# A change to a kernel

A Trainium2 kernel in Tile. Each change is traced through the code before it is run; then its result is given, and at the end why.

## The kernel

This version passes the check below. Lines that stand in the diff are not repeated here, as marked.

~~~python
# ... lines 1 to 4 stand in the diff
from concourse import mybir
# ... lines 6 to 18 stand in the diff
    tc: tile.TileContext,
    x: bass.AP,
# ... lines 21 to 27 stand in the diff
    nc = tc.nc
    B, L, D = x.shape
    NF = ffn_w.shape[0]
    C = D // P
# ... lines 32 to 313 stand in the diff
    import concourse.bacc as bacc
    from concourse.bass_utils import run_bass_kernel_spmd
    given = {k.removeprefix("L0_cond_"): np.asarray(a) for k, a in inputs.items()}
    x = given["x"]
    D = x.shape[2]
# ... lines 319 to 336 stand in the diff
        ),
    }
    arrays = {f"in_{k}": np.ascontiguousarray(a) for k, a in arrays.items()}
    nc = bacc.Bacc("TRN2", target_bir_lowering=False, num_devices=1)
    args = [
        nc.dram_tensor(k, a.shape, mybir.dt.from_np(a.dtype), kind="ExternalInput").ap() for k, a in arrays.items()
    ]
    args.append(nc.dram_tensor("out", x.shape, F32, kind="ExternalOutput").ap())
    with tile.TileContext(nc) as tc:
        tile_cond_transformer_block(tc, *args)
    return run_bass_kernel_spmd(nc, [arrays], core_ids=[0]).results[0]["out"]
~~~

## The check

Each version is built for the chip and then run in the instruction-level simulator with its race detector on. The run must end, and the outputs must be finite and agree with the reference within bounds. A version can fail by a data race, a semaphore race, a deadlock, NaN or inf, wrong values, a read of memory that it has not written, or a refusal by the build. The simulator fills memory that was never written with NaN and refuses most reads of bytes that still belong to an earlier tile. Tile gives a tile its slot at its first write; tiles of one tag take their slots in the order in which the code first writes them, while other ready work may be reordered; a deadlock over slots is found when the kernel is built.

## Change 1, to the kernel above

~~~diff
--- before.py
+++ after.py
@@ -1,4 +1,5 @@
 import math
+from collections import deque
 from contextlib import ExitStack
 import concourse.bass as bass
 import concourse.tile as tile
@@ -6,13 +7,19 @@
 from concourse.masks import make_identity
 from concourse._compat import with_exitstack
 F32 = mybir.dt.float32
+F32R = mybir.dt.float32r
+I32 = mybir.dt.int32
 AF = mybir.ActivationFunctionType
 ALU = mybir.AluOpType
 AX = mybir.AxisListType
 PSUM = bass.MemoryType.PSUM
+DRAM = bass.MemoryType.DRAM
 P = 128
 EPS = 1e-6
 N_HEADS = 16
+NB = 512
+def raw(ap):
+    return ap.bitcast(F32)
 @with_exitstack
 def tile_cond_transformer_block(
     ctx: ExitStack,
@@ -21,7 +28,8 @@
     cond_t: bass.AP,
     mod_w: bass.AP,
     mod_b: bass.AP,
-    attn_w: bass.AP,
+    qk_w: bass.AP,
+    vo_w: bass.AP,
     ffn_w: bass.AP,
     out: bass.AP,
 ):
@@ -32,282 +40,478 @@
     DH = D // N_HEADS
     HG = P // DH
     T = L // P
+    NH = L // NB
+    TB = NB // P
     NT = B * T
-    NB = 512
-    NH = L // NB
     SCALE = 1.0 / math.sqrt(DH)
+    KROWS = 3 * DH
     const = ctx.enter_context(tc.tile_pool(name="const", bufs=1))
-    xpool = ctx.enter_context(tc.tile_pool(name="xpool", bufs=1))
+    dram = ctx.enter_context(tc.tile_pool(name="dram", bufs=1, space=DRAM))
     ident = const.tile([P, P], F32, tag="ident", name="ident")
     make_identity(nc, ident)
-    eps = const.tile([P, 1], F32, tag="eps", name="eps")
-    nc.vector.memset(eps, EPS)
-    ssq = const.tile([P, 2, NT], F32, tag="ssq", name="ssq")
-    inv = const.tile([P, 2, NT], F32, tag="inv", name="inv")
+    ones = const.tile([P, DH], F32, tag="ones", name="ones")
+    nc.vector.memset(ones, 1.0)
     mod = const.tile([P, 4 * C, B], F32, tag="mod", name="mod")
-    xs = [xpool.tile([P, D], F32, tag=f"x{t}", name=f"x{t}") for t in range(NT)]
+    def dram_tile(shape, name: str):
+        return dram.tile(shape, F32, tag=name, name=name)
+    x1_d = [dram_tile([P, D], f"x1d{t}") for t in range(NT)]
+    ffn_d = [dram_tile([P, 2, 3 * D], f"ffnd{f}") for f in range(NF)]
     def x_rows(ap: bass.AP, t: int):
         return ap[t // T, (t % T) * P : (t % T + 1) * P, :]
-    def square_sum(norm: int, t: int, scratch):
-        nc.scalar.activation(scratch, xs[t], AF.Square, accum_out=ssq[:, norm, t : t + 1])
-    def inverse_rms(norm: int, b: int):
-        cols = inv[:, norm, b * T : (b + 1) * T]
-        nc.scalar.activation(cols, ssq[:, norm, b * T : (b + 1) * T], AF.Sqrt, bias=eps, scale=1.0 / D)
-        nc.vector.reciprocal(cols, cols)
-    def normed(norm: int, t: int, sb, ps, dst, col: int):
+    def split(hi, lo, src, eng=None):
+        nc.scalar.copy(hi, src)
+        (eng or nc.vector).tensor_tensor(lo, src, raw(hi), ALU.subtract)
+    def inverse_rms(sb, ssq, name: str):
+        n = ssq.shape[1]
+        v, r, w = (sb.tile([P, n], F32, tag=f"rs{k}", name=f"{name}_{k}", bufs=2) for k in range(3))
+        nc.vector.tensor_scalar(v, ssq, 1.0 / D, EPS, ALU.mult, ALU.add)
+        half = w.bitcast(I32)
+        nc.vector.tensor_scalar(half, v.bitcast(I32), 1, None, ALU.logical_shift_right)
+        nc.vector.tensor_scalar(r.bitcast(I32), half, -1.0, float(0x5F3759DF), ALU.mult, ALU.add)
+        for _ in range(4):
+            nc.vector.tensor_tensor(w, r, r, ALU.mult)
+            nc.vector.tensor_tensor(w, w, v, ALU.mult)
+            nc.vector.tensor_scalar(w, w, -0.5, 1.5, ALU.mult, ALU.add)
+            nc.vector.tensor_tensor(r, r, w, ALU.mult)
+        return r
+    def normed(sb, ps, norm: int, t: int, xt, inv, yh, yl, col: int):
         b = t // T
         xn = sb.tile([P, D], F32, tag="xn", name=f"xn{norm}_{t}", bufs=2)
-        nc.vector.tensor_scalar_mul(xn, xs[t], inv[:, norm, t : t + 1])
+        nc.vector.tensor_scalar_mul(xn, xt, inv)
         pt = ps.tile([P, NB], F32, tag="w", name=f"pn{norm}_{t}")
         for c in range(C):
             nc.tensor.transpose(pt[:, c * P : (c + 1) * P], xn[:, c * P : (c + 1) * P], ident)
+        y = sb.tile([P, C, P], F32, tag="y32", name=f"y{norm}_{t}", bufs=2)
         for c in range(C):
             nc.vector.tensor_scalar(
-                dst[:, c, col : col + P],
+                y[:, c, :],
                 pt[:, c * P : (c + 1) * P],
                 mod[:, 2 * norm * C + c, b : b + 1],
                 mod[:, (2 * norm + 1) * C + c, b : b + 1],
                 ALU.mult,
                 ALU.add,
             )
+        split(yh[:, :, col : col + P], yl[:, :, col : col + P], y)
+    def three(out_ap, wh, wl, mh, ml, first: bool, last: bool):
+        nc.tensor.matmul(out_ap, wl, mh, start=first, stop=False)
+        nc.tensor.matmul(out_ap, wh, ml, start=False, stop=False)
+        nc.tensor.matmul(out_ap, wh, mh, start=False, stop=last)
     with ExitStack() as phase:
-        wpool = phase.enter_context(tc.tile_pool(name="wpool", bufs=1))
         sb = phase.enter_context(tc.tile_pool(name="sb", bufs=2))
-        ps = phase.enter_context(tc.tile_pool(name="ps", bufs=3, space=PSUM))
-        ps_sc = phase.enter_context(tc.tile_pool(name="ps_sc", bufs=2, space=PSUM))
+        ps = phase.enter_context(tc.tile_pool(name="ps", bufs=2, space=PSUM))
+        ps_st = phase.enter_context(tc.tile_pool(name="ps_st", bufs=3, space=PSUM))
+        ps_s = phase.enter_context(tc.tile_pool(name="ps_s", bufs=2, space=PSUM))
         ps_av = phase.enter_context(tc.tile_pool(name="ps_av", bufs=1, space=PSUM))
-        wq, wk, wv, wo = (wpool.tile([P, C, D], F32, tag=f"w{i}", name=f"w{i}") for i in range(4))
-        condT = const.tile([P, B], F32, tag="condT", name="condT")
-        modw = sb.tile([P, 4 * D], F32, tag="v", name="modw", bufs=1)
-        modb = const.tile([P, 4 * C], F32, tag="modb", name="modb")
+        kst = [sb.tile([P, HG, L], F32R, tag=f"kst{i}", name=f"kst{i}", bufs=1) for i in range(2)]
+        for k in kst:
+            nc.gpsimd.memset(raw(k[KROWS : KROWS + 1]), 1.0)
+        qk_d, o_d, v_d = {}, {}, {}
+        for b in range(B):
+            for h in range(NH):
+                o_d[b, h] = dram_tile([P, C, 2, NB], f"od{b}_{h}")
+                for hg in range(C):
+                    for which in range(2):
+                        qk_d[b, hg, which, h] = dram_tile([2, DH, HG, NB], f"qkd{b}_{hg}_{which}_{h}")
+            v_d[b] = dram_tile([P, T, D], f"vd{b}")
+        wqk_d = {(i, hg): dram_tile([P, 2 * D], f"wqkd{i}_{hg}") for i in range(2) for hg in range(C)}
+        wvo_d = {i: dram_tile([P, 2, C * D], f"wvod{i}") for i in range(2)}
+        condT = sb.tile([P, B], F32, tag="condT", name="condT", bufs=1)
+        modw = sb.tile([P, 4 * D], F32, tag="wvo", name="modw", bufs=1)
+        modb = sb.tile([P, 4 * C], F32, tag="modb", name="modb", bufs=1)
         nc.scalar.dma_start(out=condT, in_=cond_t)
         nc.scalar.dma_start(out=modb, in_=mod_b)
         nc.scalar.dma_start(out=modw, in_=mod_w)
-        for t in range(T):
-            nc.sync.dma_start(out=xs[t], in_=x_rows(x, t))
-        for i, w in ((2, wv), (0, wq), (1, wk), (3, wo)):
-            nc.scalar.dma_start(out=w, in_=attn_w[i])
-        for t in range(T, NT):
-            nc.sync.dma_start(out=xs[t], in_=x_rows(x, t))
         pm = ps.tile([P, 4 * C, B], F32, tag="w", name="pm")
         for j in range(4 * C):
             nc.tensor.matmul(pm[:, j, :], modw[:, j * P : (j + 1) * P], condT, start=True, stop=True)
         nc.vector.tensor_tensor(mod, pm, modb.unsqueeze(2).to_broadcast([P, 4 * C, B]), ALU.add)
-        yT, v, qk, oT = {}, {}, {}, {}
-        def norm1_stat(b: int, t: int):
-            scratch = sb.tile([P, D], F32, tag="xn", name=f"sq1_{b}_{t}", bufs=2)
-            square_sum(0, b * T + t, scratch)
-        def norm1_tile(b: int, t: int):
-            if t == 0:
-                yT[b] = sb.tile([P, C, L], F32, tag="yT", name=f"yT{b}", bufs=1)
-            normed(0, b * T + t, sb, ps, yT[b], t * P)
-        def project_qk(b: int, hg: int, which: int, half: int):
-            if (which, half) == (0, 0):
-                qk[b, hg] = sb.tile([P, 2, L], F32, tag="qk", name=f"qk{b}_{hg}", bufs=2)
-            w = (wq, wk)[which]
-            pp = ps.tile([P, NB], F32, tag="w", name=f"pqk{b}_{hg}_{which}_{half}")
-            for c in range(C):
+        made = set()
+        stored = set()
+        def weights_qk(i: int, hg: int, name: str):
+            wt = sb.tile([P, 2, C, P], F32R, tag="wqk", name=f"wqk{name}", bufs=3)
+            flat = wt.rearrange("p s c m -> p (s c m)")
+            if (i, hg) in made:
+                nc.sync.dma_start(out=raw(flat), in_=wqk_d[i, hg])
+            else:
+                made.add((i, hg))
+                st = sb.tile([P, D], F32, tag="stage", name=f"st{name}", bufs=2)
+                nc.sync.dma_start(out=st, in_=qk_w[i, hg])
+                split(flat[:, :D], flat[:, D:], st)
+                nc.sync.dma_start(out=wqk_d[i, hg], in_=raw(flat))
+            return wt
+        held = {}
+        def weights_vo(i: int, name: str):
+            if held.get("i") == i:
+                return held["wt"]
+            wt = sb.tile([P, 2, C, D], F32R, tag="wvo", name=f"wvo{name}", bufs=1)
+            flat = wt.rearrange("p s c m -> p s (c m)")
+            if i in made:
+                nc.sync.dma_start(out=raw(flat), in_=wvo_d[i])
+            else:
+                made.add(i)
+                for c in range(C):
+                    st = sb.tile([P, D], F32, tag="stage", name=f"st{name}_{c}", bufs=2)
+                    nc.sync.dma_start(out=st, in_=vo_w[i, c])
+                    split(wt[:, 0, c], wt[:, 1, c], st)
+                nc.sync.dma_start(out=wvo_d[i], in_=raw(flat))
+            held.update(i=i, wt=wt)
+            return wt
+        yT = {}
+        def norm_block(b: int, h: int):
+            xt, inv = {}, {}
+            def stat():
+                ssq = sb.tile([P, TB], F32, tag="ssq", name=f"ssq1_{b}_{h}")
+                for i in range(TB):
+                    t = b * T + h * TB + i
+                    xt[i] = sb.tile([P, D], F32, tag="xt", name=f"xt{t}", bufs=TB)
+                    nc.sync.dma_start(out=xt[i], in_=x_rows(x, t))
+                    scr = sb.tile([P, D], F32, tag="xn", name=f"sq1_{t}", bufs=2)
+                    nc.scalar.activation(scr, xt[i], AF.Square, accum_out=ssq[:, i : i + 1])
+                inv[0] = inverse_rms(sb, ssq, f"ir1_{b}_{h}")
+            def one(i: int):
+                if i == 0:
+                    yT[b, h] = sb.tile([P, 2, C, NB], F32R, tag="yT", name=f"yT{b}_{h}", bufs=2)
+                y = yT[b, h]
+                normed(sb, ps, 0, b * T + h * TB + i, xt[i], inv[0][:, i : i + 1], y[:, 0], y[:, 1], i * P)
+            return [stat] + [lambda i=i: one(i) for i in range(TB)]
+        def project_qk(b: int, hg: int, which: int, h: int, shared):
+            got = {}
+            def half(k: int):
+                if k == 0:
+                    if which not in shared:
+                        shared[which] = weights_qk(which, hg, f"{b}_{hg}_{which}_{h}")
+                    got["pp"] = ps.tile([P, NB], F32, tag="w", name=f"pqk{b}_{hg}_{which}_{h}")
+                pp, wt, y = got["pp"], shared[which], yT[b, h]
+                for c in (2 * k, 2 * k + 1):
+                    three(pp, wt[:, 0, c], wt[:, 1, c], y[:, 0, c], y[:, 1, c], c == 0, c == C - 1)
+                if k == 1:
+                    e = sb.tile([P, 2, NB], F32R, tag="qke", name=f"qke{b}_{hg}_{which}_{h}")
+                    scale = 1.0 if which else SCALE
+                    nc.scalar.mul(e[:, 0], pp, scale)
+                    nc.vector.scalar_tensor_tensor(e[:, 1], pp, scale, raw(e[:, 0]), ALU.mult, ALU.subtract)
+                    for j in range(HG):
+                        nc.sync.dma_start(
+                            out=qk_d[b, hg, which, h][:, :, j, :].rearrange("s p n -> p s n"),
+                            in_=raw(e[j * DH : (j + 1) * DH]),
+                        )
+                    if h == NH - 1:
+                        stored.add((b, hg, which))
+            return [lambda: half(0), lambda: half(1)]
+        def project_v(b: int, t: int):
+            got = {}
+            def half(k: int):
+                if k == 0:
+                    got["w"] = weights_vo(0, f"v{b}_{t}")
+                    got["pp"] = ps.tile([P, NB], F32, tag="w", name=f"pv{b}_{t}")
+                pp, wt, y = got["pp"], got["w"], yT[b, t // TB]
+                cols = slice(t % TB * P, (t % TB + 1) * P)
+                for c in (2 * k, 2 * k + 1):
+                    three(pp, y[:, 0, c, cols], y[:, 1, c, cols], wt[:, 0, c], wt[:, 1, c], c == 0, c == C - 1)
+                if k == 1:
+                    ve = sb.tile([P, D], F32, tag="ve", name=f"ve{b}_{t}", bufs=1)
+                    nc.scalar.copy(ve, pp)
+                    nc.sync.dma_start(out=v_d[b][:, t, :], in_=ve)
+            return [lambda: half(0), lambda: half(1)]
+        def project_out(b: int, t: int):
+            got = {}
+            def half(k: int):
+                if k == 0:
+                    got["w"] = weights_vo(1, f"o{b}_{t}")
+                    got["o"] = sb.tile([P, C, 2, P], F32R, tag="ot", name=f"ot{b}_{t}")
+                    cols = slice(t % TB * P, (t % TB + 1) * P)
+                    nc.sync.dma_start(
+                        out=raw(got["o"]).rearrange("p c s n -> p (c s) n"),
+                        in_=o_d[b, t // TB][:, :, :, cols].rearrange("p c s n -> p (c s) n"),
+                    )
+                    got["x"] = sb.tile([P, D], F32, tag="xo", name=f"xo{b}_{t}")
+                    nc.sync.dma_start(out=got["x"], in_=x_rows(x, b * T + t))
+                    got["pp"] = ps.tile([P, NB], F32, tag="w", name=f"po{b}_{t}")
+                pp, wt, o = got["pp"], got["w"], got["o"]
+                for c in (2 * k, 2 * k + 1):
+                    three(pp, o[:, c, 0], o[:, c, 1], wt[:, 0, c], wt[:, 1, c], c == 0, c == C - 1)
+                if k == 1:
+                    nc.vector.tensor_tensor(got["x"], pp, got["x"], ALU.add)
+                    nc.sync.dma_start(out=x1_d[b * T + t], in_=got["x"])
+            return [lambda: half(0), lambda: half(1)]
+        def split_ffn(f: int, a: int):
+            st = sb.tile([P, D], F32, tag="stage", name=f"fst{f}_{a}", bufs=2)
+            nc.sync.dma_start(out=st, in_=ffn_w[f, :, a * D : (a + 1) * D])
+            e = sb.tile([P, 2, D], F32R, tag="fse", name=f"fse{f}_{a}", bufs=1)
+            split(e[:, 0], e[:, 1], st)
+            nc.sync.dma_start(out=ffn_d[f][:, :, a * D : (a + 1) * D], in_=raw(e))
+        units = [(b, hg, h) for b in range(B) for hg in range(C) for h in range(NH)]
+        NU = len(units)
+        qst, vt = {}, {}
+        def load_k(b: int, hg: int):
+            assert (b, hg, 1) in stored
+            k = kst[(b * C + hg) % 2]
+            for h in range(NH):
+                cols = slice(h * NB, (h + 1) * NB)
+                src = qk_d[b, hg, 1, h].rearrange("s p j n -> (s p) j n")
+                nc.sync.dma_start(out=raw(k[0:DH, :, cols]), in_=src[0:DH])
+                nc.sync.dma_start(out=raw(k[DH:KROWS, :, cols]), in_=src)
+        def load_v(b: int, hg: int):
+            vt[b, hg] = sb.tile([P, T, P], F32, tag="vt", name=f"vt{b}_{hg}")
+            nc.sync.dma_start(out=vt[b, hg], in_=v_d[b][:, :, hg * P : (hg + 1) * P])
+        def load_q(u: int):
+            b, hg, h = units[u]
+            q = sb.tile([P, HG, NB], F32R, tag="qst", name=f"qst{u}", bufs=2)
+            assert (b, hg, 0) in stored
+            src = qk_d[b, hg, 0, h].rearrange("s p j n -> (s p) j n")
+            nc.sync.dma_start(out=raw(q[0 : 2 * DH]), in_=src)
+            nc.sync.dma_start(out=raw(q[2 * DH : KROWS]), in_=src[0:DH])
+            qst[u] = q
+        nmax = {}
+        def max_pass(u: int, n: int):
+            b, hg, _ = units[u]
+            if n == 0:
+                nmax[u] = sb.tile([P, 2, HG * TB], F32, tag="nmax", name=f"nmax{u}")
+            half, j, qt = n % NH, n // NH // TB, n // NH % TB
+            s = ps_s.tile([P, NB], F32, tag="s", name=f"s{u}_{n}")
+            nc.tensor.matmul(
+                s,
+                qst[u][0:KROWS, j, qt * P : (qt + 1) * P],
+                kst[(b * C + hg) % 2][0:KROWS, j, half * NB : (half + 1) * NB],
+                start=True,
+                stop=True,
+            )
+            nc.vector.tensor_reduce(nmax[u][:, half, n // NH : n // NH + 1], s, AX.X, ALU.max, negate=True)
+        NM = HG * TB * NH
+        def max_rows(u: int):
+            nm = sb.tile([P, HG * TB], F32, tag="nm", name=f"nm{u}")
+            nc.vector.tensor_tensor(nm, nmax[u][:, 0], nmax[u][:, 1], ALU.min)
+            pm = ps.tile([P, P], F32, tag="w", name=f"pm{u}")
+            nc.tensor.transpose(pm[0 : HG * TB], nm, ident)
+            row = sb.tile([HG * TB, P], F32R, tag="row", name=f"row{u}")
+            nc.scalar.copy(row, pm[0 : HG * TB])
+            rm = dram_tile([1, HG * NB], f"rm{u}")
+            nc.sync.dma_start(out=rm.rearrange("o (p n) -> (o p) n", n=P), in_=raw(row))
+            nc.sync.dma_start(out=raw(qst[u][KROWS : KROWS + 1]).rearrange("o j n -> o (j n)"), in_=rm)
+        probs, accs, avs = {}, {}, {}
+        def weights(u: int, k: int, j: int):
+            b, hg, _ = units[u]
+            if j == 0:
+                probs[u, k] = sb.tile([P, HG, NB], F32, tag="prob", name=f"prob{u}_{k}", bufs=3)
+            st = ps_st.tile([P, NB], F32, tag="st", name=f"st{u}_{k}_{j}")
+            nc.tensor.matmul(
+                st,
+                kst[(b * C + hg) % 2][0 : KROWS + 1, j, k * P : (k + 1) * P],
+                qst[u][0 : KROWS + 1, j, :],
+                start=True,
+                stop=True,
+            )
+            nc.scalar.activation(probs[u, k][:, j], st, AF.Exp)
+        def weighted(u: int, k: int):
+            b, hg, h = units[u]
+            if k == 0:
+                avs[u] = ps_av.tile([P, NB], F32, tag="av", name=f"av{u}")
+            for j in range(HG):
                 nc.tensor.matmul(
-                    pp,
-                    w[:, c, hg * P : (hg + 1) * P],
-                    yT[b][:, c, half * NB : (half + 1) * NB],
-                    start=(c == 0),
-                    stop=(c == C - 1),
+                    avs[u][j * DH : (j + 1) * DH],
+                    vt[b, hg][:, k, j * DH : (j + 1) * DH],
+                    probs[u, k][:, j],
+                    start=(k == 0),
+                    stop=(k == T - 1),
                 )
-            dst = qk[b, hg][:, which, half * NB : (half + 1) * NB]
-            if which == 0:
-                nc.vector.tensor_scalar_mul(dst, pp, SCALE)
-            else:
-                nc.scalar.copy(dst, pp)
-        def project_v(b: int):
-            v[b] = sb.tile([P, T, D], F32, tag="v", name=f"v{b}", bufs=1)
-            for t in range(T):
-                pp = ps.tile([P, NB], F32, tag="w", name=f"pv{b}_{t}")
-                for c in range(C):
-                    nc.tensor.matmul(
-                        pp, yT[b][:, c, t * P : (t + 1) * P], wv[:, c, :], start=(c == 0), stop=(c == C - 1)
-                    )
-                if t % 2:
-                    nc.scalar.copy(v[b][:, t, :], pp)
-                else:
-                    nc.vector.tensor_copy(v[b][:, t, :], pp)
-        def project_out(b: int, t: int):
-            pp = ps.tile([P, NB], F32, tag="w", name=f"po{b}_{t}")
-            for c in range(C):
-                nc.tensor.matmul(
-                    pp, oT[b, c][:, t * P : (t + 1) * P], wo[:, c, :], start=(c == 0), stop=(c == C - 1)
+            if k == 1:
+                accs[u] = sb.tile([P, HG, NB], F32, tag="acc", name=f"acc{u}", bufs=1)
+                nc.gpsimd.tensor_tensor(accs[u], probs[u, 0], probs[u, 1], ALU.add)
+            elif k > 1:
+                nc.gpsimd.tensor_tensor(accs[u], accs[u], probs[u, k], ALU.add)
+            if k == T - 1:
+                a = sb.tile([P, NB], F32, tag="avs", name=f"avs{u}", bufs=1)
+                nc.scalar.copy(a, avs[u])
+                avs[u] = a
+        def normalize(u: int):
+            b, hg, h = units[u]
+            pp = ps.tile([P, NB], F32, tag="w", name=f"psum{u}")
+            for j in range(HG):
+                nc.tensor.matmul(pp[j * DH : (j + 1) * DH], ones, accs[u][:, j], start=True, stop=True)
+            sums = sb.tile([P, NB], F32, tag="sums", name=f"sums{u}", bufs=1)
+            nc.scalar.copy(sums, pp)
+            few = sb.tile([P, NB // DH], F32, tag="few", name=f"few{u}")
+            sd = dram_tile([HG, NB], f"sd{u}")
+            for j in range(HG):
+                nc.sync.dma_start(out=sd[j : j + 1], in_=sums[j * DH : j * DH + 1])
+            nc.sync.dma_start(out=few, in_=sd.rearrange("j (p f) -> (j p) f", p=DH))
+            nc.vector.reciprocal(few, few)
+            rd = dram_tile([P, NB // DH], f"rd{u}")
+            nc.sync.dma_start(out=rd, in_=few)
+            recb = sb.tile([P, NB], F32, tag="recb", name=f"recb{u}", bufs=1)
+            for j in range(HG):
+                nc.sync.dma_start(
+                    out=recb[j * DH : (j + 1) * DH],
+                    in_=rd[j * DH : (j + 1) * DH].rearrange("(o p) f -> o (p f)", o=1).to_broadcast([DH, NB]),
                 )
-            xt = xs[b * T + t]
-            nc.vector.tensor_tensor(xt, pp, xt, ALU.add)
-            scratch = sb.tile([P, D], F32, tag="xn", name=f"sq2_{b}_{t}", bufs=2)
-            square_sum(1, b * T + t, scratch)
-        live = {}
-        def scores(b: int, hg: int, qt: int, pair: int):
-            if pair == 0:
-                sums = sb.tile([P, HG], F32, tag="sums", name=f"sums{b}_{hg}_{qt}", bufs=3)
-                live[b, hg, qt] = (sums, {}, {})
-            sums, probs, _ = live[b, hg, qt]
-            heads = (2 * pair, 2 * pair + 1)
-            sc = {j: ps_sc.tile([P, L], F32, tag="sc", name=f"sc{b}_{hg}_{qt}_{j}") for j in heads}
-            for half in range(NH):
-                for j in heads:
-                    rows = slice(j * DH, (j + 1) * DH)
-                    nc.tensor.matmul(
-                        sc[j][:, half * NB : (half + 1) * NB],
-                        qk[b, hg][rows, 0, qt * P : (qt + 1) * P],
-                        qk[b, hg][rows, 1, half * NB : (half + 1) * NB],
-                        start=True,
-                        stop=True,
-                    )
-            for j in heads:
-                nmax = sb.tile([P, 1], F32, tag="nmax", name=f"nmax{b}_{hg}_{qt}_{j}", bufs=4)
-                nc.vector.tensor_reduce(nmax, sc[j], AX.X, ALU.max, negate=True)
-                probs[j] = sb.tile([P, L], F32, tag="prob", name=f"prob{b}_{hg}_{qt}_{j}", bufs=4)
-                nc.scalar.activation(probs[j], sc[j], AF.Exp, bias=nmax, accum_out=sums[:, j : j + 1])
-        def transposes(b: int, hg: int, qt: int, pair: int):
-            _, probs, probsT = live[b, hg, qt]
-            for j in (2 * pair, 2 * pair + 1):
-                probsT[j] = sb.tile([P, L], F32, tag="probT", name=f"probT{b}_{hg}_{qt}_{j}", bufs=6)
-                for half in range(NH):
-                    pt = ps.tile([P, NB], F32, tag="w", name=f"pt{b}_{hg}_{qt}_{j}_{half}")
-                    for k in range(NB // P):
-                        col = half * NB + k * P
-                        nc.tensor.transpose(pt[:, k * P : (k + 1) * P], probs[j][:, col : col + P], ident)
-                    dst = probsT[j][:, half * NB : (half + 1) * NB]
-                    if half:
-                        nc.scalar.copy(dst, pt)
-                    else:
-                        nc.vector.tensor_copy(dst, pt)
-        def weighted_sum(b: int, hg: int, qt: int):
-            sums, _, probsT = live.pop((b, hg, qt))
-            rec = sb.tile([P, HG], F32, tag="rec", name=f"rec{b}_{hg}_{qt}")
-            nc.vector.reciprocal(rec, sums)
-            recb = sb.tile([P, HG, DH], F32, tag="recb", name=f"recb{b}_{hg}_{qt}")
-            nc.vector.tensor_copy(recb, rec.unsqueeze(2).to_broadcast([P, HG, DH]))
-            av = ps_av.tile([P, P], F32, tag="av", name=f"av{b}_{hg}_{qt}")
+            o = avs[u]
+            nc.vector.tensor_tensor(o, o, recb, ALU.mult)
+            e = sb.tile([P, 2, NB], F32R, tag="oe", name=f"oe{u}", bufs=1)
+            split(e[:, 0], e[:, 1], o)
+            nc.sync.dma_start(out=o_d[b, h][:, hg], in_=raw(e))
+        queue = deque()
+        def enqueue(pieces):
+            queue.extend(pieces)
+        def queue_qk(b: int, hgs, hs):
+            for hg in hgs:
+                shared = {}
+                for which in (1, 0):
+                    for h in hs:
+                        enqueue(project_qk(b, hg, which, h, shared))
+        def queue_batch(b: int):
+            for h in range(NH):
+                enqueue(norm_block(b, h))
+                queue_qk(b, range(C), [h])
+                for i in range(TB):
+                    enqueue(project_v(b, h * TB + i))
+        def drain():
+            while queue:
+                queue.popleft()()
+        for h in range(NH):
+            enqueue(norm_block(0, h))
+        queue_qk(0, [0], range(NH))
+        for t in range(T):
+            enqueue(project_v(0, t))
+        drain()
+        queue_qk(0, range(1, C), range(NH))
+        queue_batch(1)
+        def max_steps(u: int):
+            for n in range(NM):
+                yield n
+        load_k(0, 0)
+        load_v(0, 0)
+        load_q(0)
+        for n in range(NM):
+            max_pass(0, n)
+        max_rows(0)
+        load_q(1)
+        late = deque()
+        chunks = deque((f, a) for f in range(NF) for a in range(3))
+        for u, (b, hg, h) in enumerate(units):
+            if (hg, h) == (0, 0) and 0 < b < B - 1:
+                queue_batch(b + 1)
             for k in range(T):
+                todo = NM // T if u + 1 < NU else 0
                 for j in range(HG):
-                    head = hg * HG + j
-                    nc.tensor.matmul(
-                        av[j * DH : (j + 1) * DH, :],
-                        v[b][:, k, head * DH : (head + 1) * DH],
-                        probsT[j][:, k * P : (k + 1) * P],
-                        start=(k == 0),
-                        stop=(k == T - 1),
-                    )
-            pr = ps.tile([P, P], F32, tag="w", name=f"pr{b}_{hg}_{qt}")
-            nc.tensor.transpose(pr, recb.rearrange("p h d -> p (h d)"), ident)
-            recT = sb.tile([P, P], F32, tag="recT", name=f"recT{b}_{hg}_{qt}")
-            nc.scalar.copy(recT, pr)
-            if qt == 0:
-                oT[b, hg] = sb.tile([P, L], F32, tag=f"oT{hg}", name=f"oT{b}_{hg}", bufs=1)
-            nc.vector.tensor_tensor(oT[b, hg][:, qt * P : (qt + 1) * P], av, recT, ALU.mult)
-        def ahead(b: int, hg: int, n: int):
-            if hg == C - 2 and b + 1 < B and n % 2:
-                norm1_stat(b + 1, n // 2)
-            if hg < C - 1:
-                if n % 4 == 2:
-                    project_qk(b, hg + 1, n // 8, n // 4 % 2)
-            elif b + 1 < B:
-                if n == 0:
-                    inverse_rms(0, b + 1)
-                if n < T:
-                    norm1_tile(b + 1, n)
-                elif n % 2:
-                    project_qk(b + 1, 0, (n - T) // 4, (n - T) // 2 % 2)
-        def finish(b: int, hg: int, qt: int, pair: int):
-            transposes(b, hg, qt, pair)
-            if pair == 0:
-                return
-            weighted_sum(b, hg, qt)
-            if hg == C - 1:
-                project_out(b, qt)
-                if qt == T - 1:
-                    inverse_rms(1, b)
-                    if b + 1 < B:
-                        project_v(b + 1)
-        for t in range(T):
-            norm1_stat(0, t)
-        inverse_rms(0, 0)
-        for t in range(T):
-            norm1_tile(0, t)
-        project_v(0)
-        for which in range(2):
-            for half in range(NH):
-                project_qk(0, 0, which, half)
-        before = None
-        for b in range(B):
-            for hg in range(C):
-                for n in range(2 * T):
-                    step = (b, hg, n // 2, n % 2)
-                    scores(*step)
-                    ahead(b, hg, n)
-                    if before is not None:
-                        finish(*before)
-                    before = step
-        finish(*before)
+                    weights(u, k, j)
+                    for n in range(k * todo + j * todo // HG, k * todo + (j + 1) * todo // HG):
+                        max_pass(u + 1, n)
+                    if j == 1:
+                        if k:
+                            weighted(u, k - 1)
+                        elif u:
+                            weighted(u - 1, T - 1)
+                            normalize(u - 1)
+                            pb, phg, ph = units[u - 1]
+                            if phg == C - 1:
+                                for i in range(TB):
+                                    late.append(project_out(pb, ph * TB + i))
+                steps_left = (C - hg) * NH * T - (h * T + k)
+                rate = -(-len(queue) // steps_left) if queue else 0
+                for _ in range(rate):
+                    queue.popleft()()
+                if not queue and late:
+                    for _ in range(1):
+                        if not queue and late:
+                            enqueue(late.popleft())
+                        queue.popleft()()
+                if b > 0 and chunks and k % 2 == 0:
+                    split_ffn(*chunks.popleft())
+                if k == T - 1:
+                    if h == 0 and b * C + hg + 1 < B * C:
+                        load_k((b * C + hg + 1) // C, (b * C + hg + 1) % C)
+                    if h == 1 and b * C + hg + 1 < B * C:
+                        load_v((b * C + hg + 1) // C, (b * C + hg + 1) % C)
+                    if u + 1 < NU:
+                        max_rows(u + 1)
+                    if u + 2 < NU:
+                        load_q(u + 2)
+            if h == NH - 1 and hg == C - 1:
+                drain()
+        weighted(NU - 1, T - 1)
+        normalize(NU - 1)
+        for i in range(TB):
+            late.append(project_out(B - 1, (NH - 1) * TB + i))
+        while late:
+            enqueue(late.popleft())
+        drain()
+        while chunks:
+            split_ffn(*chunks.popleft())
     with ExitStack() as phase:
         fpool = phase.enter_context(tc.tile_pool(name="fpool", bufs=1))
         sb = phase.enter_context(tc.tile_pool(name="sb2", bufs=2))
         ps = phase.enter_context(tc.tile_pool(name="ps2", bufs=4, space=PSUM))
         ps_acc = phase.enter_context(tc.tile_pool(name="ps_acc", bufs=1, space=PSUM))
-        fw = []
-        for f in range(NF):
-            w = fpool.tile([P, 3, D], F32, tag=f"f{f}", name=f"f{f}")
-            nc.sync.dma_start(out=w.rearrange("p a d -> p (a d)"), in_=ffn_w[f])
-            fw.append(w)
-        TB = NB // P
-        y2T, twice = {}, {}
+        fh = {}
+        def load_lo(n: int, f: int):
+            if n == 0:
+                fh[f] = fpool.tile([P, 3, D], F32R, tag=f"fh{f}", name=f"fh{f}")
+                nc.sync.dma_start(out=raw(fh[f]).rearrange("p a d -> p (a d)"), in_=ffn_d[f][:, 0])
+            lo = sb.tile([P, 3, D], F32R, tag="fl", name=f"fl{n}_{f}", bufs=3)
+            nc.sync.dma_start(out=raw(lo).rearrange("p a d -> p (a d)"), in_=ffn_d[f][:, 1])
+            return lo
+        y2T, twice, x1t, inv2 = {}, {}, {}, {}
+        def norm2_stat(n: int):
+            ssq = sb.tile([P, TB], F32, tag="ssq", name=f"ssq2_{n}")
+            for i in range(TB):
+                t = n * TB + i
+                x1t[t] = sb.tile([P, D], F32, tag="x1", name=f"x1_{t}", bufs=TB)
+                nc.sync.dma_start(out=x1t[t], in_=x1_d[t])
+                xr = sb.tile([P, D], F32, tag="xr", name=f"xr{t}", bufs=2 * TB)
+                nc.sync.dma_start(out=xr, in_=x_rows(x, t))
+                scr = sb.tile([P, D], F32, tag="xn", name=f"sq2_{t}", bufs=2)
+                nc.scalar.activation(scr, x1t[t], AF.Square, accum_out=ssq[:, i : i + 1])
+                nc.gpsimd.tensor_tensor(xr, xr, x1t[t], ALU.add)
+                twice[t] = xr
+            inv2[n] = inverse_rms(sb, ssq, f"ir2_{n}")
         def norm2_tile(n: int, i: int):
             t = n * TB + i
             if i == 0:
-                y2T[n] = sb.tile([P, C, NB], F32, tag="y2T", name=f"y2T{n}")
-            normed(1, t, sb, ps, y2T[n], i * P)
-            xr = sb.tile([P, D], F32, tag="xr", name=f"xr{t}", bufs=TB + 1)
-            nc.scalar.dma_start(out=xr, in_=x_rows(x, t))
-            nc.gpsimd.tensor_tensor(xr, xr, xs[t], ALU.add)
-            twice[t] = xr
+                y2T[n] = sb.tile([P, 2, C, NB], F32R, tag="y2T", name=f"y2T{n}")
+            y = y2T[n]
+            normed(sb, ps, 1, t, x1t.pop(t), inv2[n][:, i : i + 1], y[:, 0], y[:, 1], i * P)
         def hidden(n: int, f: int):
+            lo = load_lo(n, f)
             parts = []
+            y = y2T[n]
             for a in range(2):
                 pp = ps.tile([P, NB], F32, tag="w", name=f"ph{n}_{f}_{a}")
                 for c in range(C):
-                    nc.tensor.matmul(
-                        pp,
-                        fw[f][:, a, c * P : (c + 1) * P],
-                        y2T[n][:, c, :],
-                        start=(c == 0),
-                        stop=(c == C - 1),
-                    )
+                    cols = slice(c * P, (c + 1) * P)
+                    three(pp, fh[f][:, a, cols], lo[:, a, cols], y[:, 0, c], y[:, 1, c], c == 0, c == C - 1)
                 parts.append(pp)
             gate, hid = parts
             h = sb.tile([P, NB], F32, tag="h", name=f"h{n}_{f}")
             nc.scalar.activation(h, gate, AF.Sigmoid)
             nc.vector.tensor_tensor(h, gate, h, ALU.mult)
             nc.vector.tensor_tensor(h, hid, h, ALU.mult)
-            return h
-        def accumulate(n: int, f: int, h, acc):
+            e = sb.tile([P, 2, NB], F32R, tag="he", name=f"he{n}_{f}")
+            split(e[:, 0], e[:, 1], h, nc.gpsimd)
+            return e, lo
+        def accumulate(n: int, f: int, e, lo, acc):
             for i in range(TB):
-                nc.tensor.matmul(
-                    acc[i], h[:, i * P : (i + 1) * P], fw[f][:, 2, :], start=(f == 0), stop=(f == NF - 1)
-                )
+                cols = slice(i * P, (i + 1) * P)
+                three(acc[i], e[:, 0, cols], e[:, 1, cols], fh[f][:, 2], lo[:, 2], f == 0, f == NF - 1)
                 if f == NF - 1:
                     t = n * TB + i
                     res = twice.pop(t)
                     nc.vector.tensor_tensor(res, acc[i], res, ALU.add)
                     nc.sync.dma_start(out=x_rows(out, t), in_=res)
+        norm2_stat(0)
         for i in range(TB):
             norm2_tile(0, i)
         before = None
         for n in range(NT // TB):
             acc = [ps_acc.tile([P, D], F32, tag=f"acc{i}", name=f"acc{n}_{i}") for i in range(TB)]
             for f in range(NF):
-                h = hidden(n, f)
+                e, lo = hidden(n, f)
                 if before is not None:
                     accumulate(*before)
-                before = (n, f, h, acc)
-                if (n + 1) * TB < NT and f % 3 == 2 and f // 3 < TB:
-                    norm2_tile(n + 1, f // 3)
+                before = (n, f, e, lo, acc)
+                if (n + 1) * TB < NT:
+                    if f == 1:
+                        norm2_stat(n + 1)
+                    if f % 3 == 2 and f // 3 < TB:
+                        norm2_tile(n + 1, f // 3)
         accumulate(*before)
 def kernel(**inputs):
     import numpy as np
@@ -319,18 +523,19 @@
     C = D // P
     NF = given["gate_w"].shape[0] // P
     norms = ("g1", "b1", "g2", "b2")
-    def blocks(w):
-        return w.reshape(NF, P, C, P).transpose(0, 3, 2, 1).reshape(NF, P, D)
+    def blocks(w, n):
+        return w.reshape(n, P, C, P).transpose(0, 3, 2, 1).reshape(n, P, D)
     arrays = {
         "x": x,
         "cond_t": given["cond_256"].T,
         "mod_w": np.concatenate([given[f"{n}w"].T for n in norms], axis=1),
         "mod_b": np.concatenate([given[f"{n}b"].reshape(C, P) for n in norms], axis=0).T,
-        "attn_w": np.stack([given[w].reshape(D, C, P).transpose(2, 1, 0) for w in ("Wq", "Wk", "Wv", "Wo")]),
+        "qk_w": np.stack([blocks(given[w], C) for w in ("Wq", "Wk")]),
+        "vo_w": np.stack([given[w].T.reshape(C, P, D) for w in ("Wv", "Wo")]),
         "ffn_w": np.concatenate(
             [
-                blocks(given["gate_w"]),
-                blocks(given["hid_w"]),
+                blocks(given["gate_w"], NF),
+                blocks(given["hid_w"], NF),
                 given["out_w"].reshape(D, NF, P).transpose(1, 2, 0),
             ],
             axis=2,
~~~

### Trace

1. The diff, hunk by hunk.
- Imports and constants: `deque`, `F32R`, `I32`, `DRAM`, `NB = 512`, helper `raw` (bitcast to F32).
- Signature: `attn_w` becomes `qk_w`, `vo_w`.
- Setup: resident `xs` is dropped; DRAM tiles `x1_d`, `ffn_d`; `split` (hi in F32R, lo as remainder), bit-trick `inverse_rms`, `three` (three matmuls per product).
- Phase 1: PSUM pools `ps` 2, `ps_st` 3, `ps_s` 2, `ps_av` 1; key stacks `kst[0..1]`; tags `wqk`, `wvo`, `yT`, `qst`, `prob`, `acc`; q, k, v, o staged through DRAM; a work queue; the unit loop.
- Phase 2: `fh` resident, `fl` streamed, `norm2_stat`, `x1` and `xr` slots.
- Host: `blocks(w, n)`, new layouts for `qk_w`, `vo_w`.

2. Sizes. The input shapes are left out. `normed` puts C·128 columns in a `[P, NB]` tile and `project_v` copies `pp` into `[P, D]`, so D = 512, C = 4, DH = 32, HG = 4, KROWS = 96. The old `n // 4 % 2` halves give NH = 2, so L = 1024, T = 8, TB = 4, NM = 32, `todo` = 4. `queue_batch(1)` needs B ≥ 2. PSUM in phase 1: 2+3+2+1 = 8 banks; phase 2: 4+4 = 8.

3. SBUF, phase 1, KiB per partition: kst 32, wvo 16, wqk 12, stage 4, xt 8, xn 4, y32 4, yT 32, qke 8, ve 2, ot 8, xo 4, fse 4, vt 8, qst 16, prob 24, acc 8, avs 2, sums 2, recb 2, oe 4, row 1: 205 KiB = 209,920 B. Small tiles: ident 512, ones 128, nmax 2×128, nm 128, few 128, rs 6×32, ssq 64, modb 64, condT 32, mod 64·B: about 1,760 B for B up to 4. Total near 211,700 B. The Trainium skill, "SBUF — State Buffer", gives about 208 KiB usable, 212,992 B. It fits by roughly 1.2 KiB, provided small tiles pad to no more than a few dozen bytes. Phase 2: fh 6·NF, fl 18, x1 8, xr 16, xn 4, y32 4, y2T 32, h 4, he 8 = 94 + 6·NF; `f // 3 < TB` needs NF ≥ 12, giving 166 KiB at 12. NF itself is left out.

4. Are `qk_d` tiles stored before `load_k` and `load_q` (the asserts)? Queue after the prologue: 3·2·2·2 = 24 pieces, plus `queue_batch(1)` with 2·(5+16+8) = 58, total 82 over 64 steps. `rate` = ceil(82/64) = 2 while the length exceeds `steps_left`: 82−2s against 64−s meet at s = 18. After step 7, 16 pieces have run: hg 1 and hg 2 are complete, so `load_k(0, 1)` and `load_q(2)` pass. After step 17, 36 have run, then one per step until the queue empties at step 63. `load_k(1, 0)` comes at u = 6, k = 7, step 55, with 36+38 = 74 pieces run. Batch 1's h = 1 block begins at piece 24+29 = 53; the norm ends at 58, hg 0 (k then q) at 62. Stored in time. `load_v(1, 0)` at step 63 follows the last `project_v`. For batch b ≥ 1 with a successor: 58 pieces at rate 1, step 55 has run 56, and 38 are needed.

5. Who writes `kst` and `qst` before each read? Rows 0:96 come from `load_k`, row 96 from the GpSimd memset at partition 96, SBUF and F32. `max_pass(u+1, n)` for u = 1 reads `kst[1]`, loaded at the end of u = 0. `load_k(0, 2)` at the end of u = 2 overwrites `kst[0]`, last read in u = 1. `qst` row 96 is written by `max_rows(u + 1)` at k = 7 of unit u, after n = 28..31, and first read by `weights(u+1, 0, 0)`. `max_pass` reads only `0:KROWS`. `load_q(u + 2)` takes the slot of `qst[u]`, whose last reader `weights(u, 7, 3)` is already traced.

6. Arithmetic of the stacked product. k rows are hi, hi, lo (`src[0:DH]`, then `src`); q rows are hi, lo, hi. The sum is qh·kh + ql·kh + qh·kl. `negate=True` then `ALU.min` gives −max over both halves. The index `n // NH` = j·TB + qt matches `rm`'s layout `(j n)`. Any rounding of the max in `row` shifts numerator and denominator alike and cancels in `normalize`.

7. PSUM groups. In `weighted`, each head writes its own quadrant `j*DH:(j+1)*DH` with `start=(k == 0)`; the Trainium skill, "PSUM — Partial Sum Buffer", states that groups in different quadrants of one bank are independent. All four use the same operand rows 0:128, so no two row tiles meet. For tag `w` with 2 slots: a `pp` can stay open between `half(0)` and `half(1)` while `normalize` and `max_rows` allocate. Each of those is released by a ScalarE copy that does not wait on `half(1)`, so the second slot cycles.

8. Slots of `prob`, `acc`, `avs`. `probs[u, 0]` is read by the add at `k == 1`, traced in step k = 2; three are then live and `bufs=3` holds them. `accs[u]` (1 slot) is first written in step 2 of unit u, after `normalize(u - 1)` at step 0. `vt[b, hg]` is still read by `weighted(u - 1, T - 1)` after the next `load_v`; two slots cover that.

9. Single-slot `wvo` with `held`: can a new weight be written while an old one has readers pending? Late pieces start only under `if not queue`, and both halves of one projection are adjacent in the queue. `drain()` at the end of each batch finishes an open `project_out` before `queue_batch(b + 1)`. `held` always names the newest tile. The keys in `made` are tuples for qk and ints for vo, so they never collide.

10. Dtypes. The Trainium skill, "DMA: Bandwidth & Descriptors", states that a float32r destination always casts and needs GpSimd; every `nc.sync` DMA on an F32R tile goes through `raw`, F32 to F32. In `inverse_rms` the shift is a bit operation; `half·(−1) + 0x5F3759DF` runs in fp32, losing low bits of a seed only, and four Newton steps converge. `split(..., nc.gpsimd)` reads `h` and `raw(hi)` in SBUF only. The rules of the builder for F32R writes are left out.

11. Phase 2. `norm2_stat(n + 1)` at f = 1 reuses four `x1` slots freed by `norm2_tile(n, ·)` in block n−1. `xr` has 8 slots: block n−1's are released by `accumulate` at f = 0, before block n+1's load. `fl` holds two live of three. All `x1_d` and `ffn_d` tiles are written by the final `drain()` and `while chunks`. The residual stays x + x1 + ffn. `blocks(Wq, C)` gives `[hg, p, c, m]` = W[hg·128+m, c·128+p], the old lhsT.

12. Weighing. No fault is certain from the printed lines. The possible ones, in the order met: a build refusal over the 1.2 KiB SBUF margin or F32R operands, then precision. The riskiest new access is the read of `qst[u][0 : KROWS + 1]`, closed by the last DMA of `max_rows`. The version should pass.

Verdict before the run: it passes the check (chance of passing: 62 in 100).

### Result

The version passed the check.

## Why change 1 passed

A near version deadlocked:

~~~text
DeadlockException: Deadlock detected!
Tile wvov2_0_5121 (needed by I-5122, InstDMACopy from kernel.py::145) is waiting for a slot of tag 'wvo' of pool 'sb' (bufs=1); all of that tag's slots are held by wvoo0_0_3967.
Tile qst13_5617 (needed by I-5618, InstDMACopy from kernel.py::254) is waiting for a slot of tag 'qst' of pool 'sb' (bufs=2); all of that tag's slots are held by qst11_4819, qst12_5212.
Tile vt1_3_5696 (needed by I-5697, InstDMACopy from kernel.py::249) is waiting for a slot of tag 'vt' of pool 'sb' (bufs=2); all of that tag's slots are held by vt1_1_4066, vt1_2_4893.
[cut]
~~~

From that version to this one (the hunks that bear on the fault; 7 others are left out):

~~~diff
--- before.py
+++ after.py
@@ -139,5 +140,8 @@
                 nc.sync.dma_start(out=wqk_d[i, hg], in_=raw(flat))
             return wt
+        held = {}
         def weights_vo(i: int, name: str):
+            if held.get("i") == i:
+                return held["wt"]
             wt = sb.tile([P, 2, C, D], F32R, tag="wvo", name=f"wvo{name}", bufs=1)
             flat = wt.rearrange("p s c m -> p s (c m)")
@@ -151,4 +155,5 @@
                     split(wt[:, 0, c], wt[:, 1, c], st)
                 nc.sync.dma_start(out=wvo_d[i], in_=raw(flat))
+            held.update(i=i, wt=wt)
             return wt
         yT = {}
@@ -190,13 +195,14 @@
                             in_=raw(e[j * DH : (j + 1) * DH]),
                         )
+                    if h == NH - 1:
+                        stored.add((b, hg, which))
             return [lambda: half(0), lambda: half(1)]
-        def project_v(b: int, t: int, shared):
+        def project_v(b: int, t: int):
             got = {}
             def half(k: int):
                 if k == 0:
-                    if "v" not in shared:
-                        shared["v"] = weights_vo(0, f"v{b}_{t}")
+                    got["w"] = weights_vo(0, f"v{b}_{t}")
                     got["pp"] = ps.tile([P, NB], F32, tag="w", name=f"pv{b}_{t}")
-                pp, wt, y = got["pp"], shared["v"], yT[b, t // TB]
+                pp, wt, y = got["pp"], got["w"], yT[b, t // TB]
                 cols = slice(t % TB * P, (t % TB + 1) * P)
                 for c in (2 * k, 2 * k + 1):
@@ -207,10 +213,9 @@
                     nc.sync.dma_start(out=v_d[b][:, t, :], in_=ve)
             return [lambda: half(0), lambda: half(1)]
-        def project_out(b: int, t: int, shared):
+        def project_out(b: int, t: int):
             got = {}
             def half(k: int):
                 if k == 0:
-                    if "o" not in shared:
-                        shared["o"] = weights_vo(1, f"o{b}_{t}")
+                    got["w"] = weights_vo(1, f"o{b}_{t}")
                     got["o"] = sb.tile([P, C, 2, P], F32R, tag="ot", name=f"ot{b}_{t}")
                     cols = slice(t % TB * P, (t % TB + 1) * P)
@@ -222,5 +227,5 @@
                     nc.sync.dma_start(out=got["x"], in_=x_rows(x, b * T + t))
                     got["pp"] = ps.tile([P, NB], F32, tag="w", name=f"po{b}_{t}")
-                pp, wt, o = got["pp"], shared["o"], got["o"]
+                pp, wt, o = got["pp"], got["w"], got["o"]
                 for c in (2 * k, 2 * k + 1):
                     three(pp, o[:, c, 0], o[:, c, 1], wt[:, 0, c], wt[:, 1, c], c == 0, c == C - 1)
@@ -355,8 +361,7 @@
             for h in range(NH):
                 enqueue(norm_block(b, h))
-                shared = {}
                 queue_qk(b, range(C), [h])
                 for i in range(TB):
-                    enqueue(project_v(b, h * TB + i, shared))
+                    enqueue(project_v(b, h * TB + i))
         def drain():
             while queue:
@@ -383,5 +387,4 @@
         late = deque()
         chunks = deque((f, a) for f in range(NF) for a in range(3))
-        shared_o = {}
         for u, (b, hg, h) in enumerate(units):
             if (hg, h) == (0, 0) and 0 < b < B - 1:
@@ -402,15 +405,5 @@
                             if phg == C - 1:
                                 for i in range(TB):
-                                    late.append(project_out(pb, ph * TB + i, shared_o))
-                if k == 0:
-                    if h == 0 and (b * C + hg + 1) < B * C:
-                        nxt = b * C + hg + 1
-                        load_k(nxt // C, nxt % C)
-                        load_v(nxt // C, nxt % C)
-                if k == T - 1 and u + 2 < NU:
-                    max_rows(u + 1)
-                    load_q(u + 2)
-                elif k == T - 1 and u + 1 < NU:
-                    max_rows(u + 1)
+                                    late.append(project_out(pb, ph * TB + i))
                 steps_left = (C - hg) * NH * T - (h * T + k)
                 rate = -(-len(queue) // steps_left) if queue else 0
@@ -429,5 +431,5 @@
         normalize(NU - 1)
         for i in range(TB):
-            late.append(project_out(B - 1, (NH - 1) * TB + i, shared_o))
+            late.append(project_out(B - 1, (NH - 1) * TB + i))
         while late:
             enqueue(late.popleft())
~~~

The easiest place to break is tag `wvo`, with `bufs=1`, which takes Wv and Wo in turn. The rule comes from the code and the message: a new tile of that tag waits until every reader of the previous tile has finished, so no reader of the old tile may depend on the new one.

In the near version `shared_o = {}` stood outside the unit loop, so every `project_out` of every batch read the first Wo tile, `wvoo0_0_3967`. The message shows `wvov2_0_5121`, the Wv load for batch 2, waiting for that slot. The slot frees only after batch 2's `project_out`, which needs batch 2's attention, hence its v, hence `wvov2_0_5121`. The waits of `qst13_5617` and `vt1_3_5696` are likely consequences; the message is cut. Tile finds this while building, so no program results.

Here `got["w"] = weights_vo(1, f"o{b}_{t}")` asks afresh for each projection. `if held.get("i") == i: return held["wt"]` reuses only the newest tile, which `held.update(i=i, wt=wt)` records. After a switch, a new tile is written, split from `vo_w[i]` on its first use and reloaded from `wvo_d[i]` afterwards. Both halves of a projection are adjacent in the queue, so the old tile's last reader is traced before the next tile's first write. Behaviour on the chip: not run.

The trace in hindsight. The forecast was right. Step 9 decided it, with single-slot `wvo`, `held` and adjacent halves. One phrase there is false: "Late pieces start only under `if not queue`". The closing `while late: enqueue(late.popleft())` has no such test; it is harmless, since `drain()` has emptied the queue and all those pieces use Wo. Step 12 ranked the read of `qst` row 96 as riskiest; the near run points to `wvo`. The counts of steps 3 and 4 hold (211,680 B; 82, 36, 74, 62, 38 pieces). Steps 2, 3 and 10 rested on inferred shapes, padding and unseen F32R rules; `wvov2_0` shows B ≥ 3. The pass settles the SBUF margin, F32R acceptance and precision, in the build and simulator.

To carry over. When two weights alternate in a `bufs=1` tag and a dict caches the tile for deferred work, find the last reader of each cached tile and check that it is traced before, and does not depend on, the next tile written to that tag.
